# A change to a kernel

A Trainium2 kernel in raw Bass. Each change is traced through the code before it is run; then its result is given, and at the end why.

## The inputs

The reference program's inputs, by name, type and shape:

~~~text
x: float32 [128, 128, 128]
adj: float32 [128, 128, 128]
nodemask: float32 [128, 128]
L0_gnn_W1: float32 [5, 128, 256]
L0_gnn_b1: float32 [5, 256]
L0_gnn_W2: float32 [5, 256, 128]
L0_gnn_b2: float32 [5, 128]
L0_gnn_fusion_w: float32 [5]
L0_ffn_Wg: float32 [8, 128]
L0_ffn_bg: float32 [8]
L0_ffn_W1: float32 [8, 512, 128]
L0_ffn_b1: float32 [8, 512]
L0_ffn_W2: float32 [8, 128, 512]
L0_ffn_b2: float32 [8, 128]
L1_gnn_W: float32 [128, 128]
L1_gnn_b: float32 [128]
L1_ffn_sW1: float32 [128, 128]
L1_ffn_sb1: float32 [128]
L1_ffn_sW2: float32 [128, 128]
L1_ffn_sb2: float32 [128]
L1_ffn_sW3: float32 [128, 128]
L1_ffn_sb3: float32 [128]
L1_ffn_eW1: float32 [4, 128, 128]
L1_ffn_eb1: float32 [4, 128]
L1_ffn_eW2: float32 [4, 128, 64]
L1_ffn_eb2: float32 [4, 64]
L1_ffn_eW3: float32 [4, 64, 128]
L1_ffn_eb3: float32 [4, 128]
L1_ffn_gW: float32 [128, 4]
L1_ffn_gb: float32 [4]
~~~

## The kernel

This version passes the check below. Parts that the changes do not touch are left out, as marked.

~~~python
import numpy as np
import concourse.bass as bass
from concourse import mybir
from contextlib import ExitStack
F32 = mybir.dt.float32
F16 = mybir.dt.float16
F32R = mybir.dt.float32r
I32 = mybir.dt.int32
U16 = mybir.dt.uint16
ALU = mybir.AluOpType
ACT = mybir.ActivationFunctionType
AX = mybir.AxisListType
P = 128
B = 128
N = P
D = P
R = 4
# ... lines 18 to 20 left out
GN = [len(g) for g in GROUPS]
# ... lines 22 to 28 left out
E0 = 8
# ... lines 30 to 32 left out
NT = (2 * B * N + E0 * (TILE - 1)) // TILE
NTP = NT + NT % 2
TB = 8
TA = 2
NCOL = NTP * R
WW = HC * P + HC * D
EW = WW + HC + 2
E1 = 4
KV = 97
# ... lines 42 to 44 left out
def consts():
# ... lines 46 to 52 left out
    before = (i[:, None] < i[None, :]).astype(np.float32)
    b8 = (np.arange(E0)[None, :] < np.arange(E0)[:, None]).astype(np.float32)
    cf = np.concatenate([
# ... lines 56 to 58 left out
        np.broadcast_to(np.arange(P, dtype=np.float32), (P, P)),
        i[:, None].astype(np.float32),
        np.broadcast_to(np.arange(NTP, dtype=np.float32), (P, NTP)),
# ... lines 62 to 65 left out
        np.broadcast_to(np.arange(P, dtype=np.float32), (P, P)),
        np.broadcast_to(np.arange(NCOL, dtype=np.float32), (P, NCOL)),
    ], axis=1).astype(np.float16)
    selp = np.zeros((2 * R * E1, R, 2, P), np.float32)
    for k in range(R):
        for e in range(E1):
            selp[k * E1 + e::R * E1, k, e // 2, (e % 2) * 64:(e % 2) * 64 + 64] = 1
    return cf, ch, sel, selp
CF_ID, CF_PRI, CF_B8, CF_T, CF_P, CF_J = 0, P, P + E0, P + E0 + E0 * E0, 2 * P + E0 + E0 * E0, 2 * P + E0 + E0 * E0 + 1
CF_C = CF_J + NTP
CF_W = CF_C + B
CH_U, CH_1, CH_I, CH_H = 0, P, 2 * P, 3 * P
CH_W = 3 * P + NCOL
def build(nc, x_tok, x_grp, a_grp, w_grp, fus, wg, bg, w_exp, a_t, w_gcn, b_gcn, mask_t,
          w_s, b_s, e_w1, e_w2, e_w3, b_e, b_out, gw, gb, cf_d, ch_d, sel_d, selp_d, out):
    xln_d = nc.dram_tensor("xln_scratch", (B * N, D), F32, kind="Internal").ap()
    y_d = nc.dram_tensor("expert_rows_scratch", (NTP * TILE, D), F32, kind="Internal").ap()
    c_d = [nc.dram_tensor(f"group_rows_scratch{g}", (GB[g] * R * GPT[g] * GN[g], D), F32, kind="Internal").ap()
           for g in range(len(GROUPS))]
    top = ExitStack()
    with top:
        def alloc(ctx, name, shape, dt=F32):
            return ctx.enter_context(nc.sbuf_tensor(name, shape, dt))
        def bank(ctx, name, shape, dt=F32):
            return ctx.enter_context(nc.psum_tensor(name, shape, dt))
        def sem(name):
            return top.enter_context(nc.semaphore(name))
# ... lines 93 to 125 left out
        xtok = alloc(top, "xtok", [P, B, D])
        cf = alloc(top, "cf", [P, CF_W])
        ch = alloc(top, "ch", [P, CH_W], F16)
        mhalf = alloc(top, "mhalf", [P, 2 * R])
        ident = cf[:, CF_ID:CF_ID + P]
        pos_i = alloc(top, "pos_i", [P, 2, B], I32)
        prob = alloc(top, "prob", [P, 2, B])
        dis = alloc(top, "dis", [P, B])
        ids = alloc(top, "ids", [P, NCOL], I32)
        texp = alloc(top, "texp", [P, NTP], I32)
        x_loaded = sem("x_loaded")
# ... lines 137 to 146 stand in the diff
        bgs = alloc(early, "bgs", [P, E0])
        an = [alloc(early, f"an{p}", [P, 2 * R, N]) for p in range(2)]
        rc_loaded = sem("r_consts_loaded")
        an_loaded = pair("r_an_loaded")
        with ExitStack() as ctx:
# ... lines 152 to 183 left out
            c_loaded = sem("g_consts_loaded")
# ... lines 185 to 213 left out
            with nc.Block() as block:
                @block.sync
                def _(sp):
                    sp.dma_start(cf[:, :], cf_d).then_inc(c_loaded, 16)
                    sp.dma_start(ch[:, :], ch_d).then_inc(c_loaded, 16)
                    sp.dma_start(fw[:, :], fus).then_inc(c_loaded, 16)
# ... lines 220 to 222 left out
                    def store(j):
                        g, b = batch_of[j]
                        rows = GPT[g] * GN[g]
                        dst = c_d[g][b * R * rows:(b + 1) * R * rows, :].rearrange("(k r) d -> r k d", r=rows)
                        sp.wait_ge(orl_ready, j + 1)
                        sp.dma_start(dst, orl[j % 2][0:rows, :, :]).then_inc(stored[j % 2], 16)
# ... lines 229 to 255 left out
                def _(pool):
                    nc.gpsimd.memset(mhalf[:, :], -0.5).then_inc(half_set, 1)
                    pool.wait_ge(half_set, 1)
                    pool.wait_ge(c_loaded, 48)
                    plus = ident.unsqueeze(1).to_broadcast([P, R, P])
                    def body(i, p, first, middle, back):
                        j = i + p
                        if first:
# ... lines 264 to 266 left out
                            nc.gpsimd.tensor_tensor(ag[p][:, :, :], ar[p][:, :, :], plus, ALU.add)\
# ... lines 268 to 273 left out
                            nc.gpsimd.tensor_tensor(ah[p][:, :, :], ar[p][:, :, :], plus, ALU.add)\
# ... lines 275 to 300 left out
                def _(pe):
# ... lines 302 to 344 left out
                    pe.wait_ge(c_loaded, 48)
                    turns3(pe, NGB, body)
                @block.vector
                def _(dve):
                    nc.vector.memset(ones[:, :], 1.0).then_inc(set_, 1)
                    dve.wait_ge(c_loaded, 48)
                    nc.vector.reduce_max(fm[:, 0:1], fw[:, :], AX.X).then_inc(fus_s, 1)
# ... lines 352 to 354 left out
                    nc.vector.reduce_sum(fm[:, 1:2], fe[:, :], AX.X).then_inc(fus_s, 1)
                    dve.wait_ge(fus_s, 3)
                    nc.vector.reciprocal(fm[:, 2:3], fm[:, 1:2]).then_inc(fus_s, 1)
                    dve.wait_ge(fus_s, 4)
                    nc.vector.tensor_scalar(fw[:, :], fe[:, :], fm[:, 2:3], None, ALU.mult).then_inc(fus_s, 1)
                    dve.wait_ge(fus_s, 5)
                    for g in range(len(GROUPS)):
                        a = sum(GB[:g])
                        last = nc.vector.tensor_copy(wb[:, a:a + GB[g]], fw[:, g:g + 1].to_broadcast([P, GB[g]]))
# ... lines 364 to 366 left out
                    def body(i, p, first, middle, back):
# ... lines 368 to 374 left out
                        if middle:
                            dve.wait_ge(y_done, j)
                            nc.vector.tensor_tensor(ys[:, :, :], p_y[:, :, :],
                                                    dinv[q][:, :].unsqueeze(2).to_broadcast([P, R, D]), ALU.mult)\
                              .then_inc(ys_ready, 1)
                        if first:
# ... lines 381 to 386 left out
                            nc.vector.tensor_scalar(pre[p][:, 0:R], mv[p][:, :, 1], 1e-5, None, ALU.add)
                        if back:
                            dve.wait_ge(z_done, j - 1)
                            nc.vector.tensor_tensor(zs[:, :, :], p_z[:, :, :],
                                                    dinv[p][:, :].unsqueeze(2).to_broadcast([P, R, D]), ALU.mult)\
                              .then_inc(zs_ready, 1)
                        if first:
# ... lines 394 to 397 left out
                            nc.vector.tensor_tensor(pre[p][:, R:2 * R], p_deg[:, 0:R], nz[p][:, :], ALU.add)\
                              .then_inc(pre_ready, 1)
                            nc.vector.tensor_scalar(nz[p][:, :], nz[p][:, :], -1.0, 1.0, ALU.mult, ALU.add)\
                              .then_inc(dinv_s, 1)
                        if middle:
# ... lines 403 to 405 left out
                            nc.vector.tensor_scalar(wdi[q][:, :], dinv[q][:, :], wb[:, bass.ds(j - 1, 1)], None,
                                                    ALU.mult)
                            nc.vector.tensor_scalar(b2w[q][:, :], wj[q][:, GWID - D:GWID], wb[:, bass.ds(j - 1, 1)],
                                                    None, ALU.mult).then_inc(b2_s, 1)
                        if first:
                            dve.wait_ge(dinv_s, 3 * j + 1)
                            dve.wait_ge(root_done, j + 1)
                            nc.vector.tensor_tensor(dinv[p][:, :], nz[p][:, :], root[p][:, R:2 * R], ALU.mult)\
                              .then_inc(dinv_s, 1)
                            dve.wait_ge(dinv_s, 3 * j + 2)
                            nc.vector.tensor_tensor(dsc[p][:, :], dinv[p][:, :], root[p][:, 0:R], ALU.mult)\
                              .then_inc(dinv_s, 1)
                            dve.wait_ge(dinv_s, 3 * j + 3)
                            for k in range(R):
                                last = nc.vector.tensor_scalar(xs[p][:, k, :], xg[p][:, k, :], mv[p][:, k, 0:1],
                                                               dsc[p][:, k:k + 1], ALU.subtract, ALU.mult)
                            last.then_inc(xs_ready, 1)
                        if back:
                            dve.wait_ge(o_done, j - 1)
                            dve.wait_ge(b2_s, j - 1)
                            for k in range(R):
                                last = nc.vector.scalar_tensor_tensor(os_[p][:, k, :], p_o[:, k, :],
                                                                      wdi[p][:, k:k + 1], b2w[p][:, :],
                                                                      ALU.mult, ALU.add)
# ... lines 430 to 432 left out
        with ExitStack() as ctx:
            RG = 2 * R
            NB = B // RG
# ... lines 436 to 450 left out
            deg_ready = sem("r_deg_ready")
# ... lines 452 to 466 left out
            with nc.Block() as block:
                @block.sync
                def _(sp):
                    def load(j, p):
                        for g in range(len(GROUPS)):
                            src = c_d[g][0:B * GN[g], :].rearrange("(b h n) d -> (h n) b d", h=2, n=GN[g])
                            sp.dma_start(ct[p][2 * GOFF[g]:2 * GOFF[g] + 2 * GN[g], :, :],
                                         src[:, bass.ds(R * j, R), :]).then_inc(loaded[p], 16)
# ... lines 475 to 477 left out
                    def store(j, p):
                        sp.wait_ge(xl_ready, 2 * j + 2)
                        sp.dma_start(xln_d.rearrange("(b n) d -> n b d", n=N)[:, bass.ds(RG * j, RG), :],
# ... lines 481 to 484 left out
                    def adjacency(j, p):
                        sp.wait_ge(deg_ready, j)
# ... lines 487 to 492 left out
                    with sp.Fori(2, NB - 3, 2) as i:
# ... lines 494 to 497 left out
                    adjacency(NB - 1, 1)
                    for j in range(NB - 4, NB):
                        store(j, j % 2)
                    for p in range(2):
                        sp.wait_ge(stored[p], 8 * NB + 1)
                @block.gpsimd
                def _(pool):
# ... lines 505 to 508 left out
                    def degrees(i, p):
                        pool.wait_ge(an_loaded[p], 8 * i + 16)
                        pool.wait_ge(deg_ready, i + p + 1)
                        nc.gpsimd.tensor_tensor(dsum[:, :, :], dsum[:, :, :], an[p][:, :, :], ALU.add)\
                          .then_inc(deg_ready, 1)
                    nc.gpsimd.memset(dsum[:, :, :], 0.0).then_inc(deg_ready, 1)
                    roots(0, 0)
                    degrees(0, 0)
                    roots(1, 1)
                    degrees(0, 1)
                    with pool.Fori(2, NB - 1, 2) as i:
                        for p in range(2):
# ... lines 521 to 526 stand in the diff
                        j = i + p
                        if third:
                            act.wait_ge(stored[p], 8 * i - 15)
                            act.wait_ge(nb_ready, j - 1)
                            act.sem_inc(passed, 1)
# ... lines 532 to 542 left out
                    turns4(act, NB, body)
                @block.tensor
                def _(pe):
# ... lines 546 to 569 left out
                    turns4(pe, NB, body)
                @block.vector
                def _(dve):
# ... lines 573 to 576 left out
                    pri = cf[:, CF_PRI:CF_PRI + E0].unsqueeze(1).to_broadcast([P, RG, E0])
                    def largest(dst, src):
                        return nc.vector.tensor_reduce(dst[:, :], src[:, :, :], AX.X, ALU.max)
                    def same(dst, src, v):
                        return nc.vector.tensor_tensor(dst, src[:, :, :],
                                                       v[:, :].unsqueeze(2).to_broadcast([P, RG, E0]), ALU.is_equal)
                    def body(i, p, first, second, third, last_):
# ... lines 584 to 586 left out
                        if third:
                            dve.wait_ge(root_done, j - 1)
                            nc.vector.scalar_tensor_tensor(nb[p][:, :], mv[p][:, :, 0], -1.0, root[p][:, :],
                                                           ALU.mult, ALU.mult).then_inc(nb_ready, 1)
# ... lines 591 to 594 left out
                        def step(ins):
                            ins.then_inc(tk, 1)
# ... lines 597 to 604 left out
                        if second:
                            dve.wait_ge(sel_done, j)
                            dve.sem_inc(passed, 1)
                            for h in range(2):
                                rows = xtok[0:NG, :, :].rearrange("p (b h) d -> p b h d", h=2)[
                                    :, bass.ds(R * b, R), h, :]
                                last = nc.vector.tensor_tensor(rows, rows, p_sel[q][32 * h:32 * h + NG, :, :], ALU.add)
# ... lines 612 to 616 left out
                        if search:
                            dve.wait_ge(lg_ready, j - 2)
                            step(largest(tv[0], lt))
                        if second:
                            stats(range(2, 5))
                        if search:
                            after(1)
                            step(same(wd[:, :, :], lt, tv[0]))
                        if second:
                            stats(range(5, RG)).then_inc(stat_s, 1)
                        if search:
                            after(2)
                            step(nc.vector.tensor_tensor(wd[:, :, :], wd[:, :, :], pri, ALU.mult))
# ... lines 630 to 633 left out
                        if search:
                            after(3)
                            step(largest(tv[2], wd))
                        if second:
                            averages(range(R, RG)).then_inc(mv_s, 1)
                        if search:
# ... lines 640 to 643 left out
                            step(same(m0, wd, tv[2]))
                        if second:
                            dve.wait_ge(mv_s, j)
                            nc.vector.tensor_scalar(pre[q][:, :], mv[q][:, :, 1], 1e-5, None, ALU.add)\
                              .then_inc(pre_ready, 1)
                        if search:
                            after(5)
                            dve.sem_inc(passed, 1)
                            step(nc.vector.scalar_tensor_tensor(lt[:, :, :], m0, BIG, lt[:, :, :],
                                                                ALU.mult, ALU.add))
                            after(6)
                            step(largest(tv[1], lt))
                            after(7)
                            step(same(wd[:, :, :], lt, tv[1]))
                            after(8)
                            step(nc.vector.tensor_tensor(wd[:, :, :], wd[:, :, :], pri, ALU.mult))
                            dve.sem_inc(passed, 1)
                            nc.vector.tensor_tensor(dif[:, bass.ds(RG * c, RG)], tv[1][:, :], tv[0][:, :],
                                                    ALU.subtract)
                            after(9)
                            step(largest(tv[2], wd))
                            after(10)
                            dve.sem_inc(passed, 1)
                            step(same(m1, wd, tv[2]))
                        if last_:
                            dve.wait_ge(lg_done, j - 2)
                            nc.vector.tensor_tensor(lt[:, :, :],
                                                    p_lg[:, 0:RG * E0].rearrange("p (b e) -> p b e", e=E0),
                                                    bgs[:, :].unsqueeze(1).to_broadcast([P, RG, E0]), ALU.add)\
                              .then_inc(lg_ready, 1)
                    turns4(dve, NB, body)
                    body(NB + 2, 1, False, False, False, False)
# ... lines 676 to 682 stand in the diff
            tot = alloc(ctx, "tot", [P, E0], F16)
            tu = alloc(ctx, "tu", [P, E0, B], F16)
            cnt_i = alloc(ctx, "cnt_i", [P, E0], I32)
            ntl = alloc(ctx, "ntl", [P, E0])
            b8 = alloc(ctx, "b8", [P, E0, E0])
# ... lines 688 to 694 stand in the diff
            tge = alloc(ctx, "tge", [P, NTP, E0])
            tex = alloc(ctx, "tex", [P, NTP])
            lo_h = alloc(ctx, "lo_h", [P, 2, B], F16)
            iota_l = alloc(ctx, "iota_l", [P, P, TB], F16)
            hi_f = alloc(ctx, "hi_f", [P, 2, B])
# ... lines 700 to 705 left out
            p_rank = bank(ctx, "p_rank", [P, E0, B])
# ... lines 707 to 711 left out
            exp_done = sem("s_exp_done")
# ... lines 713 to 717 left out
            rank_done = sem("s_rank_done")
            hot_ready = sem("s_hot_ready")
            hot_used = sem("s_hot_used")
            hi_ready = sem("s_hi_ready")
            neg_ready = sem("s_neg_ready")
# ... lines 723 to 729 stand in the diff
                @block.gpsimd
                def _(pool):
                    pool.wait_ge(deg_safe, 1)
                    nc.gpsimd.tensor_tensor(dis_g[:, :], deg[:, :], mhalf[:, 0:1].to_broadcast([P, N]), ALU.pow)\
                      .then_inc(dis_done, 1)
                    pool.wait_ge(dis_done, 1)
# ... lines 736 to 742 stand in the diff
                    nc.scalar.activation(neg_c[:, :], cf[:, CF_C:CF_C + B], ACT.Copy, scale=-1.0)
                    act.wait_ge(hi_ready, 1)
                    nc.scalar.activation(neg_hi[:, :, :], hi_f[:, :, :], ACT.Copy, scale=-1.0).then_inc(neg_ready, 1)
                    act.wait_ge(neg_ready, 1)
                    for m in range(B // TB):
# ... lines 748 to 758 left out
                        for t in range(TA):
                            b = TB * m + TB - TA + t
                            for k in range(2):
                                last = nc.scalar.activation(hh[m % 2][:, TB - TA + t, k, :], gap[m % 2][:, t, k, :],
                                                            ACT.Relu, scale=neg_c[:, b:b + 1],
                                                            bias=cf[:, CF_C + b:CF_C + b + 1])
                        last.then_inc(act_hot, 1)
                @block.tensor
                def _(pe):
# ... lines 768 to 775 left out
                    for h in range(2):
                        e = slice(h * E0 // 2, (h + 1) * E0 // 2)
                        nc.tensor.matmul(p_rank[:, e, :], ch[:, CH_U:CH_U + P],
                                         mb[:, :, e].rearrange("p b e -> p e b"), start=True, stop=False)
                        nc.tensor.matmul(p_rank[:, e, :], ones16, tu[:, e, :], start=False, stop=True)\
# ... lines 781 to 791 left out
                    nc.tensor.transpose(p_dis[:, 0:N], dis_g[:, :], ident).then_inc(dis_turned, 1)
                @block.vector
                def _(dve):
                    count = [0]
                    def step(ins):
                        count[0] += 1
                        ins.then_inc(s, 1)
# ... lines 799 to 804 stand in the diff
                    nc.vector.tensor_copy(tot[:, :], p_tot[:, 0:E0]).then_inc(tot_ready, 1)
# ... lines 806 to 813 stand in the diff
                                                        ALU.logical_shift_right))
                    step(nc.vector.tensor_copy(ntl[:, :], cnt_i[:, :]))
                    step(nc.vector.tensor_tensor(b8[:, :, :], ntl[:, :].unsqueeze(1).to_broadcast([P, E0, E0]),
                                                 cf[:, CF_B8:CF_B8 + E0 * E0].rearrange("p (a b) -> p a b", b=E0),
# ... lines 818 to 839 stand in the diff
                    step(nc.vector.tensor_single_scalar(hi_i[:, :, :], pos_i[:, :, :], P.bit_length() - 1,
                                                        ALU.logical_shift_right))
# ... lines 842 to 851 stand in the diff
                            dve.wait_ge(hot_used, m - 1)
                        for k in range(2):
                            nc.vector.tensor_tensor(lc[m % 2][:, k, :, :], iota_l[:, :, :],
                                                    lo_h[:, k, TB * m:TB * m + TB].unsqueeze(1)
                                                    .to_broadcast([P, P, TB]), ALU.is_equal)
                        for t in range(TB - TA):
                            b = TB * m + t
                            for k in range(2):
# ... lines 860 to 865 stand in the diff
                    step(nc.vector.tensor_copy(idh[:, :], p_id[:, 0:NCOL]))
# ... lines 867 to 887 stand in the diff
            bc = [alloc(ctx, f"bc{p}", [P, EW - WW]) for p in range(2)]
            xg = [alloc(ctx, f"exg{p}", [P, R, D]) for p in range(2)]
            xh = [alloc(ctx, f"exh{p}", [P, W], F32R) for p in range(2)]
            xl = [alloc(ctx, f"exl{p}", [P, W], F32R) for p in range(2)]
            hr = [alloc(ctx, f"ehr{k}", [P, W]) for k in range(2)]
# ... lines 893 to 916 left out
            yt_ready = sem("e_yt_ready")
            yo_done = sem("e_yo_done")
            yo_ready = sem("e_yo_ready")
            stored = pair("e_stored")
# ... lines 921 to 931 stand in the diff
                            sp.wait_ge(yo_ready, i + p + 1)
# ... lines 933 to 939 stand in the diff
                        nc.gpsimd.tensor_copy(idx[p][:, :], ids[:, bass.ds(j * R, R)]).then_inc(idx_ready, 1)
                        pool.wait_ge(idx_ready, j + 1)
                        pool.sem_inc(passed, 1)
                        for k in range(R):
# ... lines 944 to 949 left out
                    with pool.Fori(2, NTP - 1, 2) as i:
# ... lines 951 to 954 left out
                def _(act):
# ... lines 956 to 983 left out
                    with act.Fori(2, NTP - 3, 2) as i:
                        turn(i, 0, True, True)
                        turn(i, 1, True, True)
                    turn(NTP - 2, 0, True, True)
                    turn(NTP - 2, 1, False, True)
                    turned(NTP - 1, NTP - 2, 1)
                @block.tensor
                def _(pe):
# ... lines 992 to 996 left out
                    def parts(dst, w_hi, w_lo, a_hi, a_lo, start, stop):
                        nc.tensor.matmul(dst, w_hi, a_hi, start=start, stop=False)
                        nc.tensor.matmul(dst, w_hi, a_lo, start=False, stop=False)
                        return nc.tensor.matmul(dst, w_lo, a_hi, start=False, stop=stop)
# ... lines 1001 to 1045 left out
                    with pe.Fori(2, NTP - 3, 2) as i:
                        turn(i, 0, True, True)
                        turn(i, 1, True, True)
                    turn(NTP - 2, 0, True, True)
                    turn(NTP - 2, 1, False, True)
                    down(NTP - 1, 1, 2)
                    down(NTP - 1, 1, 3)
                    transpose_y(NTP - 1, 1)
                @block.vector
                def _(dve):
# ... lines 1056 to 1064 left out
                    def of_tile(j):
                        e = dve.value_load(texp[0:1, bass.ds(j, 1)], min_val=0, max_val=E0 - 1)
# ... lines 1067 to 1078 left out
                    def rows(j, p):
                        dve.wait_ge(y_done, j + 1)
                        nc.vector.tensor_scalar(yt[p][:, :], p_y[p][:, :], bc[p][:, HC:HC + 1], None,
                                                ALU.add).then_inc(yt_ready, 1)
# ... lines 1083 to 1107 left out
                    with dve.Fori(2, NTP - 3, 2) as i:
                        turn(i, 0, True, True)
                        turn(i, 1, True, True)
                    turn(NTP - 2, 0, True, True)
                    turn(NTP - 2, 1, False, True)
                    rows(NTP - 1, 1)
        with ExitStack() as ctx:
            NB = B // R
            vout = alloc(ctx, "vout", [KV, R, D], F32R)
            selp = alloc(ctx, "selp", [2 * R * E1, R, 2, P], F32R)
# ... lines 1118 to 1134 left out
            he = [alloc(ctx, f"he{e}", [P, W]) for e in range(E1)]
            rp = [alloc(ctx, f"rp{k}", [P, W]) for k in range(2)]
            rc = [alloc(ctx, f"rc{k}", [P, W]) for k in range(2)]
            cw = alloc(ctx, "cw", [P, R, E1])
            cws = alloc(ctx, "cws", [P, P // (R * E1), R, E1], F32R)
            cwt = alloc(ctx, "cwt", [KV, P], F32R)
            outx = [alloc(ctx, f"outx{p}", [P, R, D]) for p in range(2)]
            sm = [alloc(ctx, f"sm{k}", [P, R, E1]) for k in range(6)]
# ... lines 1143 to 1176 left out
            exp_done = sem("l_exp_done")
# ... lines 1178 to 1188 left out
            with nc.Block() as block:
                @block.sync
                def _(sp):
# ... lines 1192 to 1203 left out
                    turns5(sp, NB, body)
                    for p in range(2):
                        sp.wait_ge(stored[p], 8 * NB + 1)
                @block.gpsimd
                def _(pool):
# ... lines 1209 to 1218 left out
                    def body(i, p, complete, norm, aggregate, hidden, finish):
                        j = i + p
                        q = 1 - p
                        more = complete and not (isinstance(j, int) and j == NB - 1)
# ... lines 1223 to 1237 left out
                    turns5(pool, NB, body)
                @block.scalar
                def _(act):
# ... lines 1241 to 1243 left out
                    def relu(c, u, dst, bias):
                        act.wait_ge(h_done, 8 * c + u + 1)
                        nc.scalar.activation(dst, p_h[u % 2][:, :], ACT.Relu, bias=bias).then_inc(h_ready, 1)
# ... lines 1247 to 1254 left out
                    def body(i, p, complete, norm, aggregate, hidden, finish):
# ... lines 1256 to 1269 left out
                        if finish:
                            act.wait_ge(ct_done, j - 3)
                            nc.scalar.activation(cwt[0:3 * R * E1, :], p_ta[0:3 * R * E1, 0, :], ACT.Copy)\
                              .then_inc(cwt_ready, 1)
                        if hidden:
                            relu(c, 0, he[0][:, :], be[:, 0:1])
                            act.wait_ge(d_ready, 2 * j - 5)
                            nc.scalar.activation(sm[1][:, :, :], sm[1][:, :, :], ACT.Exp).then_inc(exp_done, 1)
                            relu(c, 1, he[1][:, :], be[:, 1:2])
                        if norm:
                            normalise(j - 1, 0, rd)
                        if hidden:
                            relu(c, 2, he[2][:, :], be[:, 2:3])
                            relu(c, 3, he[3][:, :], be[:, 3:4])
                            act.wait_ge(d_ready, 2 * j - 4)
                            nc.scalar.activation(sv[4][:, :], sv[4][:, :], ACT.Exp).then_inc(exp_done, 1)
                        if aggregate:
                            normalise(j - 2, 1, root[1])
                        if hidden:
                            relu(c, 4, hs[0][:, :], bs[:, 0:1])
                            if finish:
                                act.wait_ge(rc_ready, 2 * j - 6)
                            relu(c, 5, rp[0][:, :], be[:, E1:E1 + 1])
                            relu(c, 6, rp[1][:, :], be[:, E1 + 1:E1 + 2])
                            relu(c, 7, hs[1][:, :], bs[:, 1:2])
                    turns5(act, NB, body)
                @block.tensor
                def _(pe):
                    def product(c, u, mms):
                        pe.wait_ge(h_ready, 8 * c + u + 1)
                        for dst, lhs, rhs in mms:
                            last = nc.tensor.matmul(dst, lhs, rhs, start=True, stop=True)
                        last.then_inc(h_done, 1)
                    def up(c, e):
                        product(c, e, [(p_h[e % 2][:, :], w1[:, e, :], x4t[:, :])])
                    def second(c, u, pair_):
                        a = 2 * pair_
                        product(c, u, [(p_h[u % 2][0:64, :], w2[:, a, :], he[a][:, :]),
                                       (p_h[u % 2][64:128, :], w2[:, a + 1, :], he[a + 1][:, :])])
                    def spread(pair_):
                        for k in range(R):
                            last = nc.tensor.matmul(p_cb[pair_][:, k, :], selp[:, k, pair_, :], cwt[0:2 * R * E1, :],
                                                    start=True, stop=True)
                        last.then_inc(cb_done, 1)
                    def body(i, p, complete, norm, aggregate, hidden, finish):
# ... lines 1315 to 1328 left out
                        if hidden:
# ... lines 1330 to 1332 left out
                            for k in range(R):
                                last = nc.tensor.matmul(p_lg[:, k * E1:(k + 1) * E1], x4t[:, k * P:(k + 1) * P],
                                                        gws[:, :], start=True, stop=True)
# ... lines 1336 to 1350 left out
                        if finish:
# ... lines 1352 to 1357 left out
                            for k in range(R):
                                nc.tensor.matmul(p_out[:, k, :], hs[1][:, k * P:(k + 1) * P], ws[:, 2 * P:3 * P],
# ... lines 1360 to 1363 left out
                        if finish:
                            for u in range(2):
                                pe.wait_ge(rc_ready, 2 * j - 7 + u)
                                for k in range(R):
                                    last = nc.tensor.matmul(p_out[:, k, :], rc[u][:, k * P:(k + 1) * P], w3[:, u, :],
                                                            start=False, stop=(u == 1 and k == R - 1))
                            last.then_inc(out_done, 1)
                        if hidden:
                            product(c, 4, [(p_h[0][:, :], ws[:, 0:P], x4t[:, :])])
                            second(c, 5, 0)
                            second(c, 6, 1)
                            product(c, 7, [(p_h[1][:, :], ws[:, P:2 * P], hs[0][:, :])])
                    pe.wait_ge(v_s, 1)
                    nc.tensor.matmul(p_out[:, 0, :], outx[1][:, 0, :], wgcn[:, :], start=True, stop=True)\
                      .then_inc(sum_done, 1)
                    pe.wait_ge(set_, 4)
                    turns5(pe, NB, body)
                @block.vector
                def _(dve):
# ... lines 1383 to 1390 left out
                    nc.vector.tensor_copy(cwt[:, :], outx[1][0:KV, 0, :])
                    nc.vector.tensor_copy(cws[:, :, :, :].rearrange("p c r e -> p (c r e)"), outx[0][:, 0, :])\
                      .then_inc(set_, 1)
                    nc.vector.tensor_copy(selp[:, :, :, :], selraw[:, :, :, :])
                    nc.vector.tensor_tensor(dm[:, :], dis[:, :], maskt[:, :], ALU.mult)
                    nc.vector.tensor_copy(vout[:, :, :], vraw[:, :, :]).then_inc(v_s, 1)
                    dve.wait_ge(v_s, 2)
                    for a, b in ((32, 64), (96, 97)):
                        hi = vout[a:b, :, :].bitcast(F32)
                        nc.vector.tensor_tensor(vout[a:b, :, :], vraw[a:b, :, :], hi, ALU.subtract)\
                          .then_inc(set_, 1)
                    dve.wait_ge(sum_done, 1)
                    nc.vector.tensor_tensor(wg1[:, :], bgcn[:, :], p_out[:, 0, :], ALU.subtract).then_inc(v_s, 1)
                    dve.wait_ge(v_s, 3)
                    nc.vector.scalar_tensor_tensor(wg1[:, :], wg1[:, :], 1.0 / D, wgcn[:, :], ALU.mult, ALU.add)\
                      .then_inc(set_, 1)
                    pri = cf[:, CF_PRI + E0 - E1:CF_PRI + E0].unsqueeze(1).to_broadcast([P, R, E1])
                    over = lambda v: v[:, :].unsqueeze(2).to_broadcast([P, R, E1])
                    row = lambda b, r: xtok[:, bass.ds(R * b + r, 1), :].rearrange("p a d -> p (a d)")
                    def largest(src, v):
                        return nc.vector.tensor_reduce(v[:, :], src[:, :, :], AX.X, ALU.max)
                    def same(dst, src, v):
                        return nc.vector.tensor_tensor(dst[:, :, :], src[:, :, :], over(v), ALU.is_equal)
                    def times(dst, src, w):
                        return nc.vector.tensor_tensor(dst[:, :, :], src[:, :, :], w, ALU.mult)
                    def body(i, p, complete, norm, aggregate, hidden, finish):
# ... lines 1417 to 1424 left out
                        def choice(k, r):
                            ins = nc.vector.scalar_tensor_tensor(row(j, r), yg[p][:, k, r, :],
                                                                 prob[:, k, bass.ds(R * j + r, 1)], row(j, r),
                                                                 ALU.mult, ALU.add)
# ... lines 1429 to 1456 left out
                        if norm:
                            dve.wait_ge(rd_s, 2 * j - 1)
                            nc.vector.scalar_tensor_tensor(nbm[:, :], mv[0][:, :, 0], -1.0, rd[:, :],
                                                           ALU.mult, ALU.mult).then_inc(rd_s, 1)
# ... lines 1461 to 1504 left out
                        if aggregate:
# ... lines 1506 to 1508 left out
                            nc.vector.tensor_tensor(batch, batch, gr[:, :, :], ALU.add).then_inc(x3_ready, 1)
                        if hidden:
                            dve.wait_ge(exp_done, 2 * j - 5)
# ... lines 1512 to 1566 left out
                        if aggregate:
                            dve.wait_ge(root_done[1], j - 1)
                            nc.vector.scalar_tensor_tensor(nb[1][:, :], mv[1][:, :, 0], -1.0, root[1][:, :],
                                                           ALU.mult, ALU.mult).then_inc(nb_ready[1], 1)
                        if hidden:
# ... lines 1572 to 1575 left out
                            dve.wait_ge(exp_done, 2 * j - 4)
# ... lines 1577 to 1589 left out
                        if finish:
# ... lines 1591 to 1593 left out
                            nc.vector.tensor_tensor(outx[p][:, :, :], xtok[:, bass.ds(R * (j - 4), R), :],
                                                    p_out[:, :, :], ALU.add).then_inc(out_ready, 1)
# ... lines 1596 to 1605 left out
def layout(x, adj, nodemask, L0_gnn_W1, L0_gnn_b1, L0_gnn_W2, L0_gnn_b2, L0_gnn_fusion_w, L0_ffn_Wg, L0_ffn_bg,
# ... lines 1607 to 1633 left out
        np.zeros((P, E0, 1), f)], axis=2)
    b_out = np.zeros((KV, R, D), f)
# ... lines 1636 to 1639 left out
    cf, ch, sel, selp = consts()
# ... lines 1641 to 1664 left out
~~~

## The check

Each version is built for the chip and then run in the instruction-level simulator with its race detector on. The run must end, and the outputs must be finite and agree with the reference within bounds. A version can fail by a data race, a semaphore race, a deadlock, NaN or inf, wrong values, a read of memory that it has not written, or a refusal by the build. The simulator fills memory that was never written with NaN and refuses most reads of bytes that still belong to an earlier tile. The race detector takes semaphore waits and drains, with what follows from them, as order. Queue order serves between TensorE's matmuls and transposes, except in the row-tile case below; on another engine it does not order a compute instruction's write after an earlier compute instruction's read, whatever the distance. It also counts as data races, when nothing orders them, two engines on one PSUM bank and 32-partition quadrant, reads included; two matmuls from different row tiles of one tiling mode into one bank and quadrant; and two Pool instructions in which different Q7 cores both read or both write the same 16 partitions, the cores being counted from each operand's start partition. A wait on an engine's compute instruction covers its earlier compute instructions. Most reads of SBUF or PSUM bytes last written under another tensor's name are refused, padding included.

## Change 1, to the kernel above

~~~diff
--- before.py
+++ after.py
@@ -137,10 +137,26 @@
         half_set = sem("half_set")
         passed = sem("passed")
         wall = alloc(top, "wall", [P, E0, EW])
+        wgcn = alloc(top, "wgcn", [P, D])
+        bgcn = alloc(top, "bgcn", [P, D])
+        maskt = alloc(top, "maskt", [P, B])
+        ws = alloc(top, "ws", [P, 3 * P])
+        bs = alloc(top, "bs", [P, 2])
+        w1 = alloc(top, "w1", [P, E1, P])
+        w2 = alloc(top, "w2", [P, E1, P // 2])
+        w3 = alloc(top, "w3", [P, 2, D])
+        be = alloc(top, "be", [P, E1 + 2])
+        vraw = alloc(top, "vraw", [KV, R, D])
+        gws = alloc(top, "gws", [P, E1])
+        gbs = alloc(top, "gbs", [P, E1])
+        selraw = alloc(top, "selraw", [2 * R * E1, R, 2, P])
+        c_loaded = sem("l_consts_loaded")
+        NC = 13
         lgp = top.enter_context(ExitStack())
         mask = [alloc(lgp, f"mask{k}", [P, B, E0]) for k in range(2)]
         dif = alloc(lgp, "dif", [P, B])
         dsum = alloc(lgp, "deg_sums", [P, 2 * R, N])
+        deg = alloc(lgp, "deg", [P, N])
         early = top.enter_context(ExitStack())
         sel = alloc(early, "sel", [2 * GR, 2 * 32])
         wgt = alloc(early, "wgt", [P, E0])
@@ -521,6 +537,13 @@
                             pool.wait_ge(xl_ready, 2 * (i + p) - 2)
                             roots(i + p, p)
                             degrees(i, p)
+                    for k, m in ((1, 4), (2, 2)):
+                        pool.wait_ge(deg_ready, NB + k)
+                        nc.gpsimd.tensor_tensor(dsum[:, 0:m, :], dsum[:, 0:m, :], dsum[:, m:2 * m, :], ALU.add)\
+                          .then_inc(deg_ready, 1)
+                    pool.wait_ge(deg_ready, NB + 3)
+                    nc.gpsimd.tensor_tensor(deg[:, :], dsum[:, 0, :], dsum[:, 1, :], ALU.add).then_inc(deg_ready, 1)
+                    pool.wait_ge(deg_ready, NB + 4)
                 @block.scalar
                 def _(act):
                     def body(i, p, first, second, third, last_):
@@ -676,7 +699,6 @@
         early.close()
         with ExitStack() as ctx:
             wide = alloc(ctx, "wide", [P, B, E0])
-            deg = alloc(ctx, "deg", [P, N])
             dis_g = alloc(ctx, "dis_g", [P, N])
             pm = alloc(ctx, "pm", [P, B])
             mb = alloc(ctx, "mb", [P, B, E0], F16)
@@ -688,7 +710,7 @@
             base = alloc(ctx, "base", [P, E0])
             end = alloc(ctx, "end", [P, E0])
             base_r = alloc(ctx, "base_r", [P, E0])
-            posf = alloc(ctx, "posf", [P, E0, B])
+            posf = alloc(ctx, "posf", [P, B, E0])
             pos_f = alloc(ctx, "pos_f", [P, 2, B])
             lo_i = alloc(ctx, "lo_i", [P, 2, B], I32)
             hi_i = alloc(ctx, "hi_i", [P, 2, B], I32)
@@ -723,7 +745,6 @@
             gap_ready = sem("s_gap_ready")
             act_hot = sem("s_act_hot")
             dis_turned = sem("s_dis_turned")
-            deg_s = sem("s_deg_s")
             deg_safe = sem("s_deg_safe")
             dis_done = sem("s_dis_done")
             with nc.Block() as block:
@@ -736,7 +757,13 @@
                 @block.sync
                 def _(sp):
                     sp.dma_start(wall[:, :, :], w_exp).then_inc(w_loaded, 16)
+                    for dst, src in ((wgcn[:, :], w_gcn), (bgcn[:, :], b_gcn), (maskt[:, :], mask_t),
+                                     (ws[:, :], w_s), (bs[:, :], b_s), (w1[:, :, :], e_w1), (w2[:, :, :], e_w2),
+                                     (w3[:, :, :], e_w3), (be[:, :], b_e), (vraw[:, :, :], b_out),
+                                     (gws[:, :], gw), (gbs[:, :], gb), (selraw[:, :, :, :], selp_d)):
+                        sp.dma_start(dst, src).then_inc(c_loaded, 16)
                     sp.wait_ge(w_loaded, 16)
+                    sp.wait_ge(c_loaded, 16 * NC)
                 @block.scalar
                 def _(act):
                     nc.scalar.activation(dif[:, :], dif[:, :], ACT.Exp).then_inc(exp_done, 1)
@@ -799,6 +826,7 @@
                         dve.wait_ge(s, count[0])
                     nc.vector.tensor_tensor(mb[:, :, :], mask[0][:, :, :], mask[1][:, :, :], ALU.add)\
                       .then_inc(mb_ready, 1)
+                    nc.vector.tensor_scalar(deg[:, :], deg[:, :], 1.0, 1e-8, ALU.add, ALU.add).then_inc(deg_safe, 1)
                     nc.vector.tensor_copy(iota_l[:, :, :],
                                                ch[:, CH_I:CH_I + P].unsqueeze(2).to_broadcast([P, P, TB]))
                     dve.wait_ge(tot_done, 1)
@@ -806,8 +834,6 @@
                     nc.vector.tensor_tensor(tu[:, :, :], p_tot[:, 0:E0].unsqueeze(2).to_broadcast([P, E0, B]),
                                             ch[:, CH_U:CH_U + P].unsqueeze(1).to_broadcast([P, E0, B]), ALU.mult)\
                       .then_inc(tu_ready, 1)
-                    nc.vector.tensor_reduce(deg[:, :], dsum[:, :, :].rearrange("p m n -> p n m"), AX.X, ALU.add)\
-                      .then_inc(deg_s, 1)
                     dve.wait_ge(cnt_done, 1)
                     step(nc.vector.tensor_scalar(cnt_i[:, :], p_cnt[:, 0:E0], float(TILE - 1), None, ALU.add))
                     step(nc.vector.tensor_single_scalar(cnt_i[:, :], cnt_i[:, :], TILE.bit_length() - 1,
@@ -818,22 +844,15 @@
                                                  ALU.mult))
                     step(nc.vector.tensor_reduce(base[:, :], b8[:, :, :], AX.X, ALU.add))
                     nc.vector.tensor_tensor(end[:, :], base[:, :], ntl[:, :], ALU.add)
-                    dve.wait_ge(deg_s, 1)
-                    nc.vector.tensor_scalar(deg[:, :], deg[:, :], 1.0, 1e-8, ALU.add, ALU.add).then_inc(deg_safe, 1)
                     step(nc.vector.tensor_scalar(base_r[:, :], base[:, :], float(TILE), None, ALU.mult))
-                    step(nc.vector.tensor_tensor(tge[:, :, :],
-                                                 cf[:, CF_J:CF_J + NTP].unsqueeze(2).to_broadcast([P, NTP, E0]),
-                                                 end[:, :].unsqueeze(1).to_broadcast([P, NTP, E0]), ALU.is_ge))
-                    step(nc.vector.tensor_reduce(tex[:, :], tge[:, :, :], AX.X, ALU.add))
-                    step(nc.vector.tensor_scalar(texp[:, :], tex[:, :], float(E0 - 1), None, ALU.min))
                     for hb in range(2):
                         dve.wait_ge(rank_done, hb + 1)
                         e = slice(hb * E0 // 2, (hb + 1) * E0 // 2)
-                        step(nc.vector.tensor_tensor(posf[:, e, :], p_rank[:, e, :],
+                        step(nc.vector.tensor_tensor(posf[:, :, e].rearrange("p b e -> p e b"), p_rank[:, e, :],
                                                      base_r[:, e].unsqueeze(2).to_broadcast([P, E0 // 2, B]), ALU.add))
                     for k in range(2):
                         step(nc.vector.tensor_tensor(wide[:, :, :], mask[k][:, :, :],
-                                                     posf[:, :, :].rearrange("p e b -> p b e"), ALU.mult))
+                                                     posf[:, :, :], ALU.mult))
                         step(nc.vector.tensor_reduce(pos_f[:, k, :], wide[:, :, :], AX.X, ALU.add))
                     step(nc.vector.tensor_copy(pos_i[:, :, :], pos_f[:, :, :]))
                     nc.vector.tensor_single_scalar(lo_i[:, :, :], pos_i[:, :, :], P - 1, ALU.bitwise_and)
@@ -842,10 +861,6 @@
                     nc.vector.tensor_copy(lo_h[:, :, :], lo_i[:, :, :])
                     step(nc.vector.tensor_copy(hi_f[:, :, :], hi_i[:, :, :]))
                     dve.sem_inc(hi_ready, 1)
-                    dve.wait_ge(exp_done, 1)
-                    step(nc.vector.tensor_scalar(pm[:, :], dif[:, :], 1.0, None, ALU.add))
-                    step(nc.vector.reciprocal(prob[:, 0, :], pm[:, :]))
-                    step(nc.vector.tensor_tensor(prob[:, 1, :], dif[:, :], prob[:, 0, :], ALU.mult))
                     iota_c = ch[:, CH_H:CH_H + NCOL]
                     for m in range(B // TB):
                         if m >= 2:
@@ -860,6 +875,15 @@
                                 last = nc.vector.tensor_scalar(hh[m % 2][:, t, k, :], iota_c, hi_f[:, k, b:b + 1],
                                                                cf[:, CF_C + b:CF_C + b + 1], ALU.is_equal, ALU.mult)
                         last.then_inc(hot_ready, 1)
+                    step(nc.vector.tensor_tensor(tge[:, :, :],
+                                                 cf[:, CF_J:CF_J + NTP].unsqueeze(2).to_broadcast([P, NTP, E0]),
+                                                 end[:, :].unsqueeze(1).to_broadcast([P, NTP, E0]), ALU.is_ge))
+                    step(nc.vector.tensor_reduce(tex[:, :], tge[:, :, :], AX.X, ALU.add))
+                    step(nc.vector.tensor_scalar(texp[:, :], tex[:, :], float(E0 - 1), None, ALU.min))
+                    dve.wait_ge(exp_done, 1)
+                    step(nc.vector.tensor_scalar(pm[:, :], dif[:, :], 1.0, None, ALU.add))
+                    step(nc.vector.reciprocal(prob[:, 0, :], pm[:, :]))
+                    step(nc.vector.tensor_tensor(prob[:, 1, :], dif[:, :], prob[:, 0, :], ALU.mult))
                     dve.wait_ge(dis_turned, 1)
                     nc.vector.tensor_copy(dis[:, :], p_dis[:, 0:N])
                     dve.wait_ge(hot_used, B // TB)
@@ -867,21 +891,6 @@
                     step(nc.vector.tensor_scalar(ids[:, :], idh[:, :].bitcast(U16), float(-CODE), 0.0,
                                                  ALU.add, ALU.max))
         lgp.close()
-        wgcn = alloc(top, "wgcn", [P, D])
-        bgcn = alloc(top, "bgcn", [P, D])
-        maskt = alloc(top, "maskt", [P, B])
-        ws = alloc(top, "ws", [P, 3 * P])
-        bs = alloc(top, "bs", [P, 2])
-        w1 = alloc(top, "w1", [P, E1, P])
-        w2 = alloc(top, "w2", [P, E1, P // 2])
-        w3 = alloc(top, "w3", [P, 2, D])
-        be = alloc(top, "be", [P, E1 + 2])
-        vraw = alloc(top, "vraw", [KV, R, D])
-        gws = alloc(top, "gws", [P, E1])
-        gbs = alloc(top, "gbs", [P, E1])
-        selraw = alloc(top, "selraw", [2 * R * E1, R, 2, P])
-        c_loaded = sem("l_consts_loaded")
-        NC = 13
         with ExitStack() as ctx:
             wh = [alloc(ctx, f"wh{p}", [P, WW], F32R) for p in range(2)]
             wl = [alloc(ctx, f"wl{p}", [P, WW], F32R) for p in range(2)]
@@ -921,11 +930,6 @@
             with nc.Block() as block:
                 @block.sync
                 def _(sp):
-                    for dst, src in ((wgcn[:, :], w_gcn), (bgcn[:, :], b_gcn), (maskt[:, :], mask_t),
-                                     (ws[:, :], w_s), (bs[:, :], b_s), (w1[:, :, :], e_w1), (w2[:, :, :], e_w2),
-                                     (w3[:, :, :], e_w3), (be[:, :], b_e), (vraw[:, :, :], b_out),
-                                     (gws[:, :], gw), (gbs[:, :], gb), (selraw[:, :, :, :], selp_d)):
-                        sp.dma_start(dst, src).then_inc(c_loaded, 16)
                     dst = y_d.rearrange("(t p) d -> p t d", p=P)
                     with sp.Fori(0, NTP - 1, 2) as i:
                         for p in range(2):
@@ -933,7 +937,6 @@
                             sp.dma_start(dst[:, bass.ds((i + p) * R, R), :], yo[p][:, :, :]).then_inc(stored[p], 16)
                     for p in range(2):
                         sp.wait_ge(stored[p], 8 * NTP + 1)
-                    sp.wait_ge(c_loaded, 16 * NC)
                 @block.gpsimd
                 def _(pool):
                     def gather(j, p):
~~~

### Trace

1. Hunks in order.
 - H1: thirteen weight tensors (`wgcn` to `selraw`), `c_loaded = sem("l_consts_loaded")` and `NC = 13` move up to just after `wall`. `deg` goes into `lgp`.
 - H2: Pool folds `dsum` into `deg`, on `deg_ready`.
 - H3: `deg` leaves the sort context.
 - H4: `posf` becomes [P, B, E0].
 - H5: `deg_s` is removed.
 - H6: the thirteen weight DMAs and a wait on `c_loaded` enter the sort block's sync queue.
 - H7: the `deg` tensor_scalar moves early on Vector.
 - H8: the `deg` reduce is removed.
 - H9: the late `deg` line and the `tge`/`tex`/`texp` steps leave; `posf` is written and read in its new layout.
 - H10, H11: the `prob` and `texp` steps move behind the one-hot loop.
 - H12 to H14: the old allocations, DMAs and wait leave the expert section.

2. Space (H1). The thirteen tensors take per partition 512+512+512+1536+8+2048+1024+1024+24+2048+16+16+4096 = 13376 bytes. They previously existed from the expert section on; now they also exist in the group, root and sort sections. The expert and last sections hold what they held before. The totals of the earlier sections need left-out allocations, so no sum can be formed, and nothing printed points to an overflow.

3. Pool fold (H2). B = 128 and RG = 8, so NB = 16. The memset brings `deg_ready` to 1, and sixteen `degrees` calls bring it to 17. First fold: waits NB+1 = 17, adds rows 4:8 to rows 0:4, gives 18. Second: waits 18, adds 2:4 to 0:2, gives 19. The last waits 19, writes `deg` from rows 0 and 1, gives 20, and Pool waits for 20. Each target equals everything posted before it. The sync side's `sp.wait_ge(deg_ready, j)` goes no higher than j = 15 and is a lower bound that the extra increments come too late to disturb. All operands are SBUF fp32 starting at partition 0, so each Q7 core stays on its own 16 partitions. An in-place add over identical elements is safe, and the waits between instructions supply the order that the check demands between Pool instructions.

4. `deg` on Vector (H3, H5, H7, H8). The in-place tensor_scalar now has no semaphore wait. Its producer finished before Pool's `pool.wait_ge(deg_ready, NB + 4)` in the previous block, so the block boundary hands it over. `deg` lives in `lgp`, which `early.close()` does not free. The consumer still has `pool.wait_ge(deg_safe, 1)`, with one increment. The only printed waiter of `deg_s` went with it.

5. `posf` (H4, H9). The write view `posf[:, :, e].rearrange("p b e -> p e b")` has shape [128, 4, 128], as do `p_rank[:, e, :]` and the broadcast `base_r`. Each pass writes half of the experts; 4*128*4 = 2048 bytes, so each pass reads one PSUM bank after its own `rank_done`. Both passes are `step`s that wait, so the product with `mask[k]` reads complete data. Only the SBUF stride differs.

6. Moved Vector steps (H9 to H11). `step` counts at trace time, so reordering keeps each wait exact. `end` is written before the `base_r` step, whose wait covers it, so the later `tge` reads it safely. `exp_done` comes from Scalar's first activation, which needs nothing from these steps, so no cycle appears. `prob` and `texp` are still written before the block ends.

7. Semaphore name (H1, H6). Question: which semaphore does `c_loaded` mean in the sort block? H1 binds `c_loaded = sem("l_consts_loaded")` before the group section opens. The group section then runs `c_loaded = sem("g_consts_loaded")` in the same Python function; a `with` opens no scope. Formerly the l-binding came after `lgp.close()`, later than the group's. Now the group's is the later one. Nothing printed between there and the sort block rebinds it, the root section's printed constants semaphore being `rc_loaded`; left-out lines are not guessed at. So in H6 both `.then_inc(c_loaded, 16)` and `sp.wait_ge(c_loaded, 16 * NC)` act on `g_consts_loaded`.

8. Its value there. The group block's sync issued `cf`, `ch` and `fw` loads with +16 each, and three engines waited for 48. `sem` enters `top`, so the semaphore is not released at the section's end, and no printed line clears it. The sort block therefore starts at 48. Thirteen DMAs raise it: 48 + 208 = 256. The wait target is 16*13 = 208, which is 48 + 160: ten DMAs' worth of increments out of thirteen.

9. Consequence. The wait can be satisfied while three DMAs' worth of increments are still missing. Which increments satisfy it is open: the Trainium skill's DMA page says that a DMA's up to sixteen engines finish independently, and that DMAs in flight sharing one semaphore can fill each other's count. Completion is not FIFO per issuing engine, so even "the first ten" is not assured. The wait on `w_loaded` beside it covers only `wall`. This is precisely a wait that different increments can meet. In the old code the l-semaphore started at 0 and 208 was its full total, with no ambiguity.

10. What follows on. H14 removed the expert block's complete wait. The reads lie a whole expert section later. In time the loads would probably have landed, so wrong values or NaN are less likely than an ordering report.

11. Other effects of the rebinding. The group block's own uses take the g-semaphore as before, and their wait for 48 is the total at that time. No printed wait expects more than 256, so a hang does not follow.

12. Weighing. The fold, the layout and the reordering close. The shadowed `c_loaded` does not: the sort block's sync waits for 208 on a semaphore already at 48 with 208 more coming. The ambiguous wait is met first, in the sort block, on every schedule; the weight reads come later. A semaphore race is forecast, with a data race on the late weights as the alternative report.

Verdict before the run: it fails with a semaphore race (chance of passing: 5 in 100).

### Result

The version failed with a semaphore race.

~~~text
SemaphoreRace: SP (I-2765) waits for semaphore $107 g_consts_loaded >= 208, which can be met by SP (I-1959) (incremented it to 64), SP (I-1960) (incremented it to 80), SP (I-1961) (incremented it to 96), SP (I-1962) (incremented it to 112), SP (I-1963) (incremented it to 128), SP (I-1964) (incremented it to 144), SP (I-1965) (incremented it to 160), SP (I-1966) (incremented it to 176), SP (I-1967) (incremented it to 192), SP (I-1968) (incremented it to 208) and also by SP (I-1962) (incremented it to 112), SP (I-1963) (incremented it to 128), SP (I-1964) (incremented it to 144), SP (I-1965) (incremented it to 160), SP (I-1966) (incremented it to 176), SP (I-1967) (incremented it to 192), SP (I-1968) (incremented it to 208), SP (I-1969) (incremented it to 224), SP (I-1970) (incremented it to 240), SP (I-1971) (incremented it to 256): on hardware the wait may pass after either.
~~~

## Trying a fix

Steps 7 to 9 found this fault: the 208 awaited on `g_consts_loaded` counts ten increments, 64 to 208, although thirteen end at 256. The repair binds `l_consts_loaded` after the group section, so the group keeps its own semaphore and all later uses of `c_loaded` get the new one.

~~~diff
--- before.py
+++ after.py
@@ -151,5 +151,4 @@
         gbs = alloc(top, "gbs", [P, E1])
         selraw = alloc(top, "selraw", [2 * R * E1, R, 2, P])
-        c_loaded = sem("l_consts_loaded")
         NC = 13
         lgp = top.enter_context(ExitStack())
@@ -698,4 +697,5 @@
                     body(NB + 2, 1, False, False, False, False)
         early.close()
+        c_loaded = sem("l_consts_loaded")
         with ExitStack() as ctx:
             wide = alloc(ctx, "wide", [P, B, E0])
~~~

The semaphore now starts the sort block at 0, and its thirteen loads bring it to exactly 208, so the wait needs all of them and the block's end hands the weights on. No space or semaphore is added. The remaining risks are a left-out use of the name in the sort section and a second fault behind this one; the traced fold, layout and reordering hold, so both weigh little. Chance of passing: 88 in 100.

The patched version passed the check.

The run confirms that the message's race is gone; on a chip the patched version was not run. The patch cures the fault: the wait's 208 is now the full total of a semaphore that starts at 0. It moves one binding line, adds no wait, and gives up neither the early loads nor another part of the change. That "all later uses" of the name get the new semaphore rests partly on left-out lines. The other hunks passed together; none was tested alone.

## Why change 1 failed

Python rebinds a name on assignment, and a `with` block opens no scope, so a use reaches the latest binding that ran before it. A wait on a count is unambiguous where every increment that it does not count is ordered after the wait, or after the increments that it counts. Here nothing orders the thirteen loads' increments among themselves, and the wait needs only ten loads' worth of them. Before the change the binding stood after `lgp.close()`, behind the group's, and 208 was that semaphore's full total.

A chip is exposed too. The Trainium skill's DMA page says that engines finish independently, that DMAs sharing a semaphore can fill each other's counts, and that completion is not FIFO per issuing engine. The wait may therefore pass with weights still in flight. Whether a later read would really find them missing is not run.

The trace in hindsight. The forecast was right. Steps 7 and 8 decided it. The message confirms the semaphore's name and its start at 48, which also settles step 7's doubt about an unseen rebinding before the sort block. Step 2 left the space total open; the build got through to the checker, and the patched version passes with the same allocations. Step 10's weight reads were not reported here.

To carry over. When an assignment such as `c_loaded = sem(...)` is moved up within one Python function, look for another binding of that name between its new place and its uses, then recount the waits from the value which the semaphore they really reach already holds.
